# A change to a kernel

A Trainium2 kernel in raw Bass. Each change is traced through the code before it is run; then its result is given, and at the end why.

## The inputs

From the reference program:

~~~python
kernel_name = 'mk_xattn_ffn_d2_seqx_r4_99bfd0'
~~~

The reference program's inputs, by name, type and shape:

~~~text
x: float32 [8, 256, 256]
ctx_1024: float32 [8, 256, 256]
L0_xattn_in_proj_w: float32 [768, 256]
L0_xattn_in_proj_b: float32 [768]
L0_xattn_out_w: float32 [256, 256]
L0_xattn_out_b: float32 [256]
L0_ffn_router_w: float32 [16, 256]
L0_ffn_gate_up_w: float32 [16, 256, 512]
L0_ffn_down_w: float32 [16, 256, 256]
L0_ffn_shared_gate_w: float32 [512, 256]
L0_ffn_shared_up_w: float32 [512, 256]
L0_ffn_shared_down_w: float32 [256, 512]
L1_xattn_Wq: float32 [256, 256]
L1_xattn_bq: float32 [256]
L1_xattn_Wk: float32 [256, 256]
L1_xattn_bk: float32 [256]
L1_xattn_Wv: float32 [256, 256]
L1_xattn_bv: float32 [256]
L1_xattn_Wo: float32 [256, 256]
L1_xattn_bo: float32 [256]
L1_ffn_W_router: float32 [256, 8]
L1_ffn_b_router: float32 [8]
L1_ffn_W1: float32 [8, 256, 1024]
L1_ffn_b1: float32 [8, 1024]
L1_ffn_W2: float32 [8, 1024, 256]
L1_ffn_b2: float32 [8, 256]
~~~

## The kernel

This version passes the check below. Parts that the changes do not touch are left out, as marked.

~~~python
from contextlib import ExitStack
import concourse.bass as bass
from concourse import mybir
def xattn_moe_program(nc, a, out):
    F32, BF16, F16 = mybir.dt.float32, mybir.dt.bfloat16, mybir.dt.float16
    U32, I32 = mybir.dt.uint32, mybir.dt.int32
    ALU, ACT, AX = mybir.AluOpType, mybir.ActivationFunctionType, mybir.AxisListType
    ds = bass.ds
    P = 128
    N, D = a["x"].shape
    T = N // P
    KD = D // P
    TC = 4
    CW = TC * P
    NC = T // TC
# ... lines 16 to 26 left out
    KV = [1, 2]
# ... lines 28 to 34 left out
    UPW = [512, 1024]
    HK = [2, 8]
    WCOL = [KD * UPW[l] + HK[l] * D for l in range(2)]
    PIECES = 16
    PER = [PIECES // e for e in NE]
# ... lines 40 to 43 left out
    assert all(s * P >= 2 * N + (e - 1) * (P - 1) for s, e in zip(NS, NE)) and NS[0] % T == 0
    STEPS = lambda n: [1 << i for i in range((n - 1).bit_length())]
    ctx = ExitStack()
    with ctx:
        def sb(name, shape, dt=F32):
            return ctx.enter_context(nc.sbuf_tensor(name, shape, dt))
        def sem(name):
            return ctx.enter_context(nc.semaphore(name))
# ... lines 52 to 54 left out
        xn_d = [dram(f"xn_d{l}", (N, D), F32) for l in range(2)]
        ranked_d = dram("ranked_d", (RANKED + 2 * N, D), F32)
        sum_d = dram("sum_d", (N + P, D), F32)
        x_res = sb("x_res", [P, T, D])
        consts = sb("consts", list(a["consts"].shape))
        ident, ltri, ones = consts[:, 0:P], consts[:, P:2 * P], consts[:, 2 * P:3 * P]
        iota_e = consts[:, 3 * P:3 * P + 16]
        iota_c = consts[:, 3 * P + 16:3 * P + 32]
        iota_s = consts[:, 3 * P + 32:3 * P + 32 + 48]
        arena = sb("arena", [P, 38656])
        k_stack, q_stack = (arena[:, w:w + 8192].bitcast(F16).rearrange("p (h t) -> p h t", h=H // 2) for w in (0, 8192))
# ... lines 66 to 79 stand in the diff
                   for w, S in zip(INV_AT, NS)]
        y_got = [arena[:, w:w + 2 * TC * D].rearrange("p (i t d) -> p i t d", i=2, t=TC) for w in (20480, 22528, 33024, 36608)]
        probs = [arena2[:, 1024 * i:1024 * (i + 1)] for i in range(4)]
        sh_hid = [arena2[:, 2048 * u:2048 * (u + 1)].rearrange("p (m t) -> p m t", m=SHB) for u in range(2)]
        v_all = arena3[:, 0:T * H * V1].rearrange("p (t h c) -> p t h c", t=T, h=H)
        xnT_all = arena3[:, 0:KD * N].rearrange("p (k t) -> p k t", k=KD)
# ... lines 86 to 105 left out
        xn = [xn_buf[:, 1024 * u:1024 * (u + 1)].rearrange("p (t d) -> p t d", t=TC) for u in range(2)]
        xnT = [xnT_buf[:, 1024 * u:1024 * (u + 1)].rearrange("p (k t) -> p k t", k=KD) for u in range(2)]
        sh_gate, sh_up = (xn_buf[:, 1024 * u:1024 * (u + 1)].rearrange("p (k n) -> p k n", k=KD) for u in range(2))
# ... lines 109 to 126 stand in the diff
        bqk_raw, bqk = sb("bqk_raw", [P, 2, KD]), sb("bqk", [P, 2, KD])
        far = arena4[0:16, 3072:3584].bitcast(F16)
        stats = sb("stats", [P, TC, 6])
        mean_var = sb("mean_var", [P, TC, 2])
        var_eps, std, rstd = (sb(n, [P, TC]) for n in ("var_eps", "std", "rstd"))
        neg_max = [sb(f"neg_max{u}", [P, H]) for u in range(2)]
        neg_maxT = sb("neg_maxT", [H, P], F16)
        att_raw = arena[:, 20480:20992]
        inv_den = sb("inv_den", [P, H, 1])
        logits = sb("logits", [P, T, 16])
# ... lines 137 to 143 stand in the diff
        slot_f = sb("slot_f", [P, 2, T])
        slot = sb("slot", [P, 2, T], I32)
        le2 = [scratch[l][:, (T * 6 + 16) * NE[l]:(T * 6 + 16 + NS[l]) * NE[l]].rearrange("p (s e) -> p s e", e=NE[l]) for l in range(2)]
# ... lines 147 to 162 left out
        bank = ctx.enter_context(nc.psum_tensor("bank", [P, 8, 512], F32))
        trT = bank[:, 0:2]
        kP, vP, qP = bank[:, 2:4], bank[:, 4:6], bank[:, 6:8]
        mx = [bank[:, 0], bank[:, 1]]
        sc = [bank[:, 2:4], bank[:, 4:6]]
        attP, misc = bank[:, 6], bank[:, 7]
        spare = bank[:, 4]
        rP = [bank[:, 6], bank[:, 7]]
        trR = bank[:, 4:6]
        posP, cntP = bank[:, 4], bank[:, 5]
        invP, gateP = cntP, posP
        sgP, suP = [bank[:, 0], bank[:, 1]], [bank[:, 2], bank[:, 3]]
        sdP = bank[:, 6:8]
        lowP = [bank[:, 0:2], bank[:, 2:4]]
        upP = [bank[:, 2 * u:2 * u + 2] for u in range(2)]
        yP = [bank[:, 4 + u, 0:D] for u in range(2)]
        rowsTP = [bank[:, 6 + u, 0:D] for u in range(2)]
        once = {n: sem(n) for n in ("consts_in", "ones_set", "far_set", "far_in", "w_in", "wqk_in", "wqk_ready", "gates_ready", "cnt_mm", "iota_ready", "bias_step", "sum_in", "out_stored")}
        x_in = [sem(f"x_in{c}") for c in range(min(NC, 2))]
        def block_sems(l):
            names = """var_ready sd_ready xn_ready bo_added k_mm v_mm tr_mm q_mm k_hi xT_ready q_hi
                kparts_ready qparts_ready v_ready chunk_step
                max_mm max_read nmt_mm nm_ready shift_in sc_mm exp_done pv_mm raw_ready ott_mm norm_step
                norm_done at_mm atT_ready op_mm x_att
                r_mm lg_ready xn_kept
                step routed
                w_hi w_lo xt_mm rows_hi rowsT_ready up_mm hid_a hidT_ready dn_mm y_ready x_ffn""".split()
            s = {n: sem(f"{n}_{l}") for n in names}
            s["k_in"], s["q_in"] = ([sem(f"{n}_in{u}_{l}") for u in range(2)] for n in "kq")
# ... lines 192 to 197 left out
            s["w_staged"] = {u: sem(f"w_staged_{u}_{l}") for u in ("a b x t w ahead".split() if l else range(3))}
# ... lines 199 to 202 left out
        B = [block_sems(l) for l in range(2)]
# ... lines 204 to 211 left out
        def low_done(eng, q):
            if q in SPLIT:
                eng.wait_ge(B[1]["half_low"], 2 * (SPLIT.index(q) + 1))
            else:
                eng.wait_ge(B[1]["w_lo"], BY_DVE.index(q) + 1)
        def after(eng, s, count):
            if not (isinstance(count, int) and count <= 0):
                eng.wait_ge(s, count)
# ... lines 220 to 258 left out
        def stacked(eng, s_in, c):
            for u in range(2):
                if c >= u:
                    eng.wait_ge(s_in[u], ((c - u) // 2 + 1) * STACKS * 16)
# ... lines 263 to 268 left out
        def load_piece0(queue, q):
            first, e = KD * UPW[0], ORDER[0][q]
            queue.dma_start(staged[0][q][:, 0:first].rearrange("p (k n) -> p k n", k=KD),
                            a["exp_up0"][e].rearrange("(k p) n -> p k n", p=P)).then_inc(B[0]["w_staged"][q % 3], 16)
            queue.dma_start(staged[0][q][:, first:WCOL[0]].rearrange("p (k n) -> p k n", k=HK[0]),
                            a["exp_dn0"][e].rearrange("(k p) n -> p k n", p=P)).then_inc(B[0]["w_staged"][q % 3], 16)
# ... lines 275 to 290 left out
        by_token = lambda x, c: x.rearrange("(t p) d -> p t d", p=P)[:, c * TC:(c + 1) * TC]
        block = ctx.enter_context(nc.Block())
        @block.sync
        def _(sp):
# ... lines 295 to 311 left out
            def keys(l, c):
                s = B[l]
                sp.wait_ge(s["kparts_ready"], c + 1)
                stack(sp, k_stack, k_parts[c % 2], c, 1, s["k_in"][c % 2])
            def queries(l, c):
                s = B[l]
                sp.wait_ge(s["qparts_ready"], c + 1)
                stack(sp, q_stack, q_parts[c % 2], c, 0, s["q_in"][c % 2])
            def attend(l):
                s = B[l]
                if l == 0:
                    for i in range(T):
# ... lines 324 to 338 left out
                        if i >= T - FIRST0:
                            sp.wait_ge(s["w_lo"], i - T + FIRST0 + 1)
                            load_piece0(sp, i - T + FIRST0 + 3)
                else:
                    for i in range(T):
# ... lines 344 to 351 left out
                            queries(1, 3)
                        if i == 5:
# ... lines 354 to 361 stand in the diff
                    sp.wait_ge(s["w_lo"], q - 2)
# ... lines 363 to 380 stand in the diff
                def step(i, u):
                    e = sp.value_load(expert[0:1, ds(i, 1)], min_val=0, max_val=NE[1] - 1)
# ... lines 383 to 391 left out
            def load_results(lo, hi):
# ... lines 393 to 395 left out
                for c in range(lo, hi):
                    after(sp, s["gathered"][c % 2], c // 2 * 2 * 16)
                    for i in range(2):
                        sp.dma_start(y_got[c][:, i], by_token(ranked_d[RANKED + i * N:RANKED + (i + 1) * N], c)).then_inc(s["gathered"][c % 2], 16)
            def load_x(c):
                of_chunk = slice(c * TC, (c + 1) * TC)
                sp.dma_start(x_res[:, of_chunk], a["x"].rearrange("(t p) d -> p t d", p=P)[:, of_chunk]).then_inc(x_in[min(c, 1)], 16)
# ... lines 403 to 408 left out
            for l in range(2):
                project(l)
                attend(l)
                if l == 0:
                    load_weights0()
                    sp.wait_ge(B[0]["x_att"], T)
                    load_attention_weights(sp, 1)
# ... lines 416 to 422 stand in the diff
                sp.wait_ge(B[1]["y_stored"][u], (NS[1] + 1 - u) // 2 * 16)
            sp.dma_start(out[0:N // 2].rearrange("(p r) d -> p (r d)", p=P), sum_d[0:N // 2].rearrange("(p r) d -> p (r d)", p=P)).then_inc(once["out_stored"], 16)
            sp.wait_ge(once["out_stored"], 2 * 16)
        @block.tensor
        def _(pe):
            mm, tr = nc.tensor.matmul, nc.tensor.transpose
            def keep_running(to, n, cols):
                for _ in range(n):
                    mm(to[:, 0:cols], ident, consts[:, 0:cols], start=True, stop=True)
            def project(l):
# ... lines 433 to 444 left out
                def turn_tokens(c, u):
                    if l == 0 and c == NC - 1:
                        pe.wait_ge(s["xT_ready"], c)
                        keep_running(trT[:, 0], 3, 3 * P)
                    pe.wait_ge(s["xn_ready"], c + 1)
                    after(pe, s["xT_ready"], c)
                    for t in range(TC):
                        for k in range(KD):
                            last = tr(trT[:, k, t * P:(t + 1) * P], xn[u][:, t, k * P:(k + 1) * P], ident)
                    last.then_inc(s["tr_mm"], 1)
                def values(c):
                    after(pe, s["v_ready"], c)
                    for t in range(TC):
# ... lines 458 to 470 left out
                def output_bias():
                    pe.wait_ge(once["w_in"], (l + 1) * W_IN)
                    for k in range(KD):
                        last = tr(bank[:, 7, k * P:(k + 1) * P], bvo[:, 0, k * P:(k + 1) * P], ident)
# ... lines 475 to 479 left out
                if l == 0:
                    pe.wait_ge(once["consts_in"], 16)
                    mm(bank[:, 6, 0:P], ones, ltri, start=True, stop=True)
                    mm(bank[:, 7, 0:1], ltri, ones[:, 0:1], start=True, stop=True).then_inc(once["cnt_mm"], 1)
# ... lines 484 to 522 left out
            def first_maxima(l, lo, hi):
                s, KW = B[l], KV[l]
# ... lines 525 to 540 left out
            def turn_first(l):
# ... lines 542 to 545 left out
                tr(mx[0][0:H, 0:P], neg_max[0][:], ident).then_inc(s["nmt_mm"], 1)
            def attend(l):
                s = B[l]
                KW = KV[l]
# ... lines 550 to 571 left out
                def turn_maxima(i, u):
                    pe.wait_ge(s["max_read"], (i + 1) * NM)
                    after(pe, s["x_att"], i - 2)
                    tr(misc[0:H, 0:P], neg_max[u][:], ident).then_inc(s["nmt_mm"], 1)
                def scores(i, p):
# ... lines 577 to 586 left out
                    last.then_inc(s["sc_mm"], 1)
                def values(i, u, half):
                    if half == 0:
                        after(pe, s["raw_ready"], i)
                    pe.wait_ge(s["exp_done"], i * NP + (half + 1) * KW)
# ... lines 592 to 599 left out
                def turn_back(i):
# ... lines 601 to 603 left out
                    for g in range(4):
                        last = tr(misc[:, g * P:(g + 1) * P], att_raw[:, g * P:(g + 1) * P], ident)
                    last.then_inc(s["ott_mm"], 1)
                def turn_attention(i):
                    pe.wait_ge(s["norm_done"], i + 1)
                    for k in range(KD):
                        last = tr(misc[:, k * P:(k + 1) * P], att[:, k * P:(k + 1) * P], ident)
# ... lines 611 to 616 left out
                def step(i, u):
# ... lines 618 to 620 left out
                    for p in range(NP):
# ... lines 622 to 624 left out
                        if first:
                            keep_running(attP, 1, 2 * P)
                        if p == 0 and isinstance(i, int) and 13 <= i < 13 + (1 if l else FIRST0):
                            keep_running(spare, 2, 2 * P)
# ... lines 629 to 652 left out
            def turn_normal(l, c):
                s = B[l]
                pe.wait_ge(s["xn_ready"], NC + c + 1)
# ... lines 656 to 662 stand in the diff
                def score(c, u):
                    if l:
                        keep_running(bank[:, 2], 2, 2 * P)
                    pe.wait_ge(s["xT_ready"], NC + c + 1)
                    after(pe, s["lg_ready"], c - 1)
                    if c == 1:
                        pe.wait_ge(s["x_att"], T)
                    for t in range(TC):
# ... lines 671 to 680 left out
            def dispatch(l):
                s, E = B[l], NE[l]
                hot = hots[l][2]
                pe.wait_ge(s["routed"], 2)
                mm(posP[:, 0:T * E], ltri, hot[:, 0:T * E], start=True, stop=True)
                mm(cntP[:, 0:T * E], ones, hot[:, 0:T * E], start=True, stop=True).then_inc(once["cnt_mm"], 1)
            def take_high(q, half):
                s, n = B[1], 2 * SPLIT.index(q) + half
                pe.wait_ge(s["w_hi"], q + 1)
                after(pe, s["half_low"], n - 1)
                high = wts[1][:, ORDER[1][q] * 2]
                for b in range(2):
                    cols = slice((2 * half + b) * 512, (2 * half + b + 1) * 512)
                    mm(lowP[half][:, b], ident, staged1[q][:, cols], start=True, stop=False)
                    last = mm(lowP[half][:, b], minus[:], high[:, cols], start=False, stop=True)
                last.then_inc(s["half_mm"], 1)
            def invert(l):
# ... lines 698 to 718 stand in the diff
                if c == 0 and m == 0:
                    pe.wait_ge(sh["w_in"], 3 * 16)
                after(pe, sh["hid"], c * SHB + m - 1)
# ... lines 722 to 727 left out
            def shared_down(c, u):
# ... lines 729 to 732 left out
                for t in range(TC):
# ... lines 734 to 737 left out
            def experts(l):
                s, S = B[l], NS[l]
                UB, KW = UPW[l] // P, HK[l]
# ... lines 741 to 746 left out
                pe.wait_ge(s["routed"], 7 if l else 5)
# ... lines 748 to 782 left out
                def turn_rows(i, u):
                    for k in range(KD):
                        last = tr(rowsTP[u][:, k * P:(k + 1) * P], rows[l][u][:, k * P:(k + 1) * P], ident)
# ... lines 786 to 792 left out
                n_first, n_second = UB * len(PASSES) * KD, KW * len(PASSES)
# ... lines 794 to 832 left out
                loaded = []
                for i in range(2):
                    may_turn(i, i)
# ... lines 836 to 842 stand in the diff
                    pe.wait_ge(s["w_lo"], PIECES)
                may_multiply(0)
                first_alone(experts_of(0, 1)[0], 0)
# ... lines 846 to 856 left out
            for l in range(2):
# ... lines 858 to 871 left out
                else:
                    take_high(4, 0)
# ... lines 874 to 877 left out
        def _(act):
            fn = nc.scalar.activation
            def project(l):
# ... lines 881 to 884 left out
                def keys(c):
                    act.wait_ge(s["k_mm"], c + 1)
                    after(act, s["k_in"][c % 2], c // 2 * STACKS * 16)
# ... lines 888 to 908 left out
                def output_bias():
                    act.wait_ge(once["bias_step"], l * 5 + 1)
                    fn(att[:], bank[:, 7, 0:D], ACT.Copy).then_inc(once["bias_step"], 1)
# ... lines 912 to 955 left out
            def attend(l):
                s = B[l]
                KW = KV[l]
                NP = 2 * KW
                def step(i, u):
                    first = isinstance(i, int) and i == 0
                    for p in range(NP):
                        half = p // KW
                        act.wait_ge(s["sc_mm"], i * NP + p + 1)
# ... lines 965 to 989 left out
            def route(l):
                s = B[l]
                def turned(c, u):
                    act.wait_ge(s["tr_mm"], NC + c + 1)
                    if l == 0:
                        fn(xnT_all[:, :, c * CW:(c + 1) * CW], trR, ACT.Copy).then_inc(s["xT_ready"], 1)
                    else:
                        after(act, s["r_mm"], c - 1)
                        fn(xnT[u], trR, ACT.Copy).then_inc(s["xT_ready"], 1)
                for c in range(NC):
# ... lines 1000 to 1003 left out
                    if l:
                        if c < EARLY1 - 1:
                            cut_high(1, c + 1)
                    elif c:
                        shared_gate(0, c - 1)
            def make_gates(l):
                s = B[l]
                act.wait_ge(s["routed"], 1)
                if l == 0:
                    fn(gates[:], top[:, :, 0:2], ACT.Sigmoid).then_inc(once["gates_ready"], 1)
                else:
                    fn(gap[:], gap[:], ACT.Exp).then_inc(once["gates_ready"], 1)
# ... lines 1016 to 1019 left out
            def shared():
                behind = {2: [2, 3], 3: [4], 4: [5], 6: [6], 7: [7], 8: [8, 9], 10: [10], 12: [11, 12], 13: [13], 14: [14], 15: [15]}
                for g in range(2, NC * SHB):
                    if g > 2:
                        shared_gate(g // SHB, g % SHB)
                    for q in behind.get(g, []):
                        if ORDER[0][q] == 10:
                            act.wait_ge(B[0]["xn_kept"], NC * 16)
                        if ORDER[0][q] == INV_AT[0] // PCOL[0]:
                            act.wait_ge(once["cnt_mm"], INVERTED[0])
                        cut_high(0, q)
                    if g == 2:
                        make_gates(0)
            def cut_high(l, q):
                s = B[l]
# ... lines 1035 to 1041 stand in the diff
                act.wait_ge(s["half_mm"], n + 1)
# ... lines 1043 to 1074 stand in the diff
                after(act, s["up_mm"], 2 * (i - 1))
                fn(rowsT[l][u][0].rearrange("p k t -> p (k t)"), rowsTP[u], ACT.Copy).then_inc(s["rows_hi"], 1)
            def experts0():
# ... lines 1078 to 1124 left out
            act.dma_start(out[N // 2:N].rearrange("(p r) d -> p (r d)", p=P), sum_d[N // 2:N].rearrange("(p r) d -> p (r d)", p=P)).then_inc(once["out_stored"], 16)
        @block.vector
        def _(dve):
# ... lines 1128 to 1145 left out
            def project(l):
# ... lines 1147 to 1168 left out
                def output_bias():
                    dve.wait_ge(once["bias_step"], l * 5 + 3)
                    v.tensor_tensor(bvo[:, 1], bank[:, 6, 0:D], bvo[:, 1], ALU.add).then_inc(once["bias_step"], 1)
# ... lines 1172 to 1200 left out
            def first_maxima(l, lo, hi):
                s, KW = B[l], KV[l]
# ... lines 1203 to 1207 left out
            def keep_first(l):
                dve.wait_ge(B[l]["nmt_mm"], 1)
                v.tensor_scalar(neg_maxT[:], mx[0][0:H, 0:P], 1 / SHIFT, None, ALU.mult).then_inc(B[l]["nm_ready"], 1)
            def attend(l):
                s = B[l]
                KW = KV[l]
# ... lines 1214 to 1221 left out
                def keep_maxima(i):
                    dve.wait_ge(s["nmt_mm"], i + 1)
                    after(dve, s["shift_in"], i * 2 * 16)
                    v.tensor_scalar(neg_maxT[:], misc[0:H, 0:P], 1 / SHIFT, None, ALU.mult).then_inc(s["nm_ready"], 1)
                def divide(i):
# ... lines 1227 to 1231 left out
                    v.tensor_tensor(att[:].rearrange("p (h d) -> p h d", h=H), sums[:, :, 0:HD],
                                    inv_den[:].to_broadcast([P, H, HD]), ALU.mult).then_inc(s["norm_done"], 1)
                def add(i):
                    dve.wait_ge(s["op_mm"], i + 1)
                    x = x_res[:, ds(i, 1)].rearrange("p o d -> p (o d)")
                    v.tensor_tensor(x, misc[:, 0:D], x, ALU.add).then_inc(s["x_att"], 1)
                chain = routing[l]
                def step(i, u):
# ... lines 1240 to 1246 left out
                    if left > 1:
                        maxima(i + 2, u, SPREAD[l][1], SPREAD[l][2 * KW + 1])
# ... lines 1249 to 1252 left out
                    if left > 1:
                        maxima(i + 2, u, SPREAD[l][2 * KW + 1], NM)
# ... lines 1255 to 1260 left out
                    if isinstance(i, int) and 12 <= i < 12 + (1 if l else FIRST0):
                        cut_low(l, i - 12)
# ... lines 1263 to 1267 left out
                        chain.then(last)
                        v.tensor_scalar(early_var, early_mean_var[:, :, 1], EPS, None, ALU.add).then_inc(s["var_ready"], 1)
                    if left == 0:
# ... lines 1271 to 1276 stand in the diff
                                divide(T - 1)
                def measure(to, i):
                    dve.wait_ge(s["x_att"], i + 1)
# ... lines 1280 to 1286 stand in the diff
                add(T - 1)
                measure(stats[:, 2], T - 2)
                measure(stats[:, 3], T - 1)
                chain.n += 2
                dve.wait_ge(chain.sem, chain.start + chain.n)
                for t in range(TC):
# ... lines 1293 to 1298 left out
            def route(l):
                s, E = B[l], NE[l]
                chain = routing[l]
                def step(c, u):
                    if l:
                        if c < EARLY1 - 1:
                            cut_low(1, c + 1)
# ... lines 1306 to 1308 left out
                    v.tensor_tensor(logits[:, ds(c * TC, TC), 0:E], rP[u][:, 0:TC * E].rearrange("p (t e) -> p t e", t=TC),
                                    router_b[:, 0:E].rearrange("p (o e) -> p o e", o=1).to_broadcast([P, TC, E]),
                                    ALU.add).then_inc(s["lg_ready"], 1)
                    dve.wait_ge(s["lg_ready"], c + 1)
                    for t in range(c * TC, (c + 1) * TC):
                        last = v.max(top[:, t], logits[:, t, 0:E])
                    chain.then(last)
                    for t in range(c * TC, (c + 1) * TC):
# ... lines 1317 to 1319 left out
            def dispatch(l):
# ... lines 1321 to 1328 left out
                dve.wait_ge(s["xn_kept"], NC * 16)
                if l == 0:
                    chain.then(v.tensor_copy(idx_f[:, 0], top_i[:, :, 0:1]))
                    v.tensor_copy(idx_f[:, 1], top_i[:, :, 1:2]).then_inc(s["routed"], 1)
                    dve.wait_ge(s["routed"], 1)
                else:
                    chain.then(v.tensor_copy(idx_f[:, 0], top_i[:, :, 0:1]))
                    chain.then(v.tensor_copy(idx_f[:, 1], top_i[:, :, 1:2]))
                    v.tensor_tensor(gap[:], top[:, :, 1], top[:, :, 0], ALU.subtract).then_inc(s["routed"], 1)
                v.tensor_tensor(h1, over_t(iota_e[:, 0:E]), idx_f[:, 0].to_broadcast([P, T, E]), ALU.is_equal)
                chain.then(v.tensor_tensor(h2, over_t(iota_e[:, 0:E]), idx_f[:, 1].to_broadcast([P, T, E]), ALU.is_equal))
                v.tensor_tensor(ha, h1, h2, ALU.add).then_inc(s["routed"], 1)
                if l == 0:
                    cut_low(0, 2)
                    cut_low(0, 3)
# ... lines 1344 to 1351 stand in the diff
                for d in STEPS(T):
                    v.tensor_copy(dst[:, 0:d], src[:, 0:d])
                    chain.then(v.tensor_tensor(dst[:, d:T], src[:, d:T], src[:, 0:T - d], ALU.add))
                    src, dst = dst, (r1 if dst is r0 else r0)
                run, other = src, dst
                if l == 0:
                    cut_low(0, 5)
# ... lines 1359 to 1375 left out
                for k in range(1, QUAD + 2):
                    chain.then(v.scalar_tensor_tensor(out=packed_f[:, 0:S - k], in0=exp_f[:, k:S], scalar=float(E ** k),
                                                      in1=packed_f[:, 0:S - k], op0=ALU.mult, op1=ALU.add))
                chain.then(v.tensor_copy(packed[:, 0:S], packed_f[:, 0:S]))
                if l == 0:
                    shared_hidden(1, 1)
                    cut_low(0, 6)
                    shared_hidden(1, 2)
                    cut_low(0, 7)
                    shared_hidden(1, 3)
                chain.then(v.tensor_tensor(base[:, 0:E], end[:, 0:E], tiles_e[:, 0:E], ALU.subtract))
                chain.then(v.tensor_scalar(base[:, 0:E], base[:, 0:E], float(P), None, ALU.mult))
                chain.then(v.tensor_tensor(other, run, cn, ALU.subtract))
                chain.then(v.tensor_tensor(other, other, over_t(base[:, 0:E]), ALU.add))
                chain.then(v.tensor_tensor(other, posP[:, 0:T * E].rearrange("p (t e) -> p t e", t=T), other, ALU.add))
                for i, h in enumerate((h1, h2)):
                    chain.then(v.tensor_tensor(cn, h, other, ALU.mult))
                    chain.then(v.reduce_sum(slot_f[:, i], cn, axis=AX.X))
# ... lines 1394 to 1400 stand in the diff
                    chain.then(v.reciprocal(gates[:, :, 0], slot_f[:, 0]))
                    chain.then(v.tensor_tensor(gates[:, :, 1], gates[:, :, 0], gap[:], ALU.mult))
# ... lines 1403 to 1405 left out
                    chain.then(v.tensor_tensor(two[:, :, :, 1], by_rank, two[:, :, :, 0], ALU.subtract))
                    inverse_values(1, gate_two).then_inc(s["routed"], 1)
                    cut_low(1, 11)
                    dve.wait_ge(once["cnt_mm"], GATED)
                    v.reduce_sum(slot_gate[:, 0:S], gateP[:, 0:2 * S].rearrange("p (v s) -> p s v", v=2), axis=AX.X).then_inc(s["routed"], 1)
            def inverse_values(l, values):
                n, S = 2 * T, NS[l]
                return v.tensor_tensor(inv_two[l], inv_one[l].rearrange("p i (o s) -> p i o s", o=1).to_broadcast([P, n, 2, S]),
                                       values[:].rearrange("p i (v o) -> p i v o", o=1).to_broadcast([P, n, 2, S]), ALU.mult)
            def inverse(l):
                s, chain, n, S = B[l], own[l], 2 * T, NS[l]
                dve.wait_ge(s["routed"], 3)
# ... lines 1418 to 1424 left out
                if l == 0:
                    shared_hidden(2, 0)
                    cut_low(0, 8)
                    cut_low(0, 9)
# ... lines 1429 to 1433 left out
                    cut_low(0, 10)
# ... lines 1435 to 1440 left out
                inverse_values(l, inv_val).then_inc(s["routed"], 1)
            def inverse_read(l):
# ... lines 1443 to 1445 left out
                if l:
                    v.tensor_scalar(pad[0][:, 0:S], tile_of, 0.0, pcol[:], ALU.is_equal, ALU.mult)
                    v.tensor_scalar(pad[1][:, 0:S], tile_of, 0.0, float(N), ALU.is_equal, ALU.mult)
                else:
                    chain.then(v.tensor_scalar(pad[1][:, 0:S], tile_of, 0.0, None, ALU.is_equal))
                    v.tensor_tensor(pad[0][:, 0:S], pad[1][:, 0:S], slot_no[:, 0:S], ALU.mult)
# ... lines 1452 to 1458 left out
                last.then_inc(s["routed"], 1)
            def shared_hidden(c, m):
# ... lines 1461 to 1464 left out
                v.tensor_tensor(sh_hid[c % 2][:, m], suP[m % 2], sh_act[:, (m % 2) * 512:(m % 2 + 1) * 512], ALU.mult).then_inc(sh["hid"], 1)
# ... lines 1466 to 1469 left out
            def cut_low(l, q):
                s = B[l]
                dve.wait_ge(s["w_hi"], q + 1)
                high, low = (wts[l][:, ds(ORDER[l][q] * 2 + part, 1)].rearrange("p o c -> p (o c)") for part in range(2))
                v.scalar_tensor_tensor(out=low, in0=staged[l][q], scalar=WS, in1=high, op0=ALU.mult, op1=ALU.subtract).then_inc(s["w_lo"], 1)
            def row_parts(l, i, u):
                s = B[l]
                dve.wait_ge(s["rows_hi"], i + 1)
                v.tensor_tensor(rowsT[l][u][1].rearrange("p k t -> p (k t)"), rowsTP[u], rowsT[l][u][0].rearrange("p k t -> p (k t)"),
                                ALU.subtract).then_inc(s["rowsT_ready"], 1)
            def hidden_parts(l, h, dst, count):
                s = B[l]
                v.tensor_copy(dst[0], h).then_inc(s["hidT_ready"], 1)
                dve.wait_ge(s["hidT_ready"], 2 * count + 1)
                v.tensor_tensor(dst[1], h, dst[0], ALU.subtract).then_inc(s["hidT_ready"], 1)
            def keep_result(l, i, w):
# ... lines 1486 to 1488 left out
                if l == 0:
                    v.tensor_scalar(y_rows[w], yP[u], 1 / (WS * HS[0]), None, ALU.mult).then_inc(s["y_ready"], 1)
                else:
                    dve.wait_ge(s["b2_in"][u], (i // 2 + 1) * 16)
                    v.scalar_tensor_tensor(out=y_rows[u], in0=yP[u], scalar=1 / (WS * HS[1]), in1=b2_row[u],
                                           op0=ALU.mult, op1=ALU.add).then_inc(s["y_step"], 1)
                    dve.wait_ge(s["y_step"], i + 1)
                    v.tensor_scalar(y_rows[u], y_rows[u], slot_gate[:, ds(i, 1)], None, ALU.mult).then_inc(s["y_ready"], 1)
            def experts(l):
                s, S = B[l], NS[l]
                def hidden0(i, u):
# ... lines 1500 to 1502 left out
                    v.scalar_tensor_tensor(out=hid[:, 0:D], in0=upP[u][:, 1, 0:D], scalar=HS[0] / WS, in1=gate_act[u],
                                           op0=ALU.mult, op1=ALU.mult).then_inc(s["hid_v"], 1)
# ... lines 1505 to 1531 left out
            def combine(l, g):
# ... lines 1533 to 1536 left out
                for i in range(2):
                    for t in range(g * T // GROUPS, (g + 1) * T // GROUPS):
                        last = v.scalar_tensor_tensor(out=x_res[:, t], in0=y_got[g][:, i, t - g * TC], scalar=gates[:, t, i:i + 1],
                                                      in1=x_res[:, t], op0=ALU.mult, op1=ALU.add)
# ... lines 1541 to 1546 left out
            v.tensor_scalar(minus[:], ident, -1 / WS, None, ALU.mult)
            dve.wait_ge(once["cnt_mm"], 1)
            v.tensor_copy(iota_b[:], bank[:, 6, 0:P]).then_inc(once["iota_ready"], 1)
            v.tensor_copy(pcol[:], bank[:, 7, 0:1]).then_inc(once["iota_ready"], 1)
# ... lines 1551 to 1553 left out
            v.tensor_scalar(slot_no[:], iota_b[:, 0:48], float(P), pcol[:], ALU.mult, ALU.add).then_inc(once["iota_ready"], 1)
            dve.wait_ge(once["iota_ready"], 5)
            for l in range(2):
# ... lines 1557 to 1560 left out
                if l == 0:
                    inverse(0)
                    cut_low(0, 11)
                    shared_add(2)
                    cut_low(0, 12)
                    inverse_read(0)
                    shared_hidden(3, 1)
                    cut_low(0, 13)
                    shared_hidden(3, 2)
                    cut_low(0, 14)
                    shared_hidden(3, 3)
                    cut_low(0, 15)
                    shared_add(3)
                else:
                    for q in range(13, PIECES):
                        cut_low(1, q)
                experts(l)
        @block.gpsimd
        def _(pool):
            pool.memset(far, SHIFT).then_inc(once["far_set"], 1)
            for l in range(2):
# ... lines 1582 to 1585 left out
                pool.wait_ge(s["qparts_ready"], NC)
                def add_bias(c, u):
                    pool.wait_ge(s["xn_ready"], c + 1)
# ... lines 1589 to 1602 stand in the diff
                if l:
                    pool.wait_ge(once["sum_in"], (NC + 1) * 16)
                if l == 0:
                    pool.wait_ge(s["w_lo"], 14)
                def get(i):
                    after(pool, s["xt_mm"], i - 1)
                    pool.indirect_dma_start(rows[l][i % 2], None, xn_d[l],
                                            bass.IndirectOffsetOnAxis(ap=get_i[:, i:i + 1], axis=0)).then_inc(s["rows_in"][i % 2], 16)
                def put(i):
# ... lines 1612 to 1615 left out
                    else:
                        after(pool, s["y_stored"][1 - i % 2], (i + 1) // 2 * 16)
                        pool.indirect_dma_start(sum_d, to, y_rows[i % 2], None, compute_op=ALU.add).then_inc(s["y_stored"][i % 2], 16)
# ... lines 1619 to 1670 left out
~~~

## The check

Each version is built for the chip and then run in the instruction-level simulator with its race detector on. The run must end, and the outputs must be finite and agree with the reference within bounds. A version can fail by a data race, a semaphore race, a deadlock, NaN or inf, wrong values, a read of memory that it has not written, or a refusal by the build. The simulator fills memory that was never written with NaN and refuses most reads of bytes that still belong to an earlier tile.

## Change 1, to the kernel above

~~~diff
--- before.py
+++ after.py
@@ -66,14 +66,14 @@
         k_parts, q_parts = ([arena[:, w + 1024 * u:w + 1024 * (u + 1)].bitcast(F16).rearrange("p (s m t) -> p s m t", s=PARTS, m=KD)
                              for u in range(2)] for w in (16384, 18432))
         arena2, arena3, arena4 = arena[:, 24576:28672], arena[:, 28672:33024], arena[:, 33024:38656]
-        xn_all = [arena[:, 16384 + 1024 * c:17408 + 1024 * c].rearrange("p (t d) -> p t d", t=TC) for c in range(NC)]
+        xn_all = [[arena[:, w + 1024 * c:w + 1024 * (c + 1)].rearrange("p (t d) -> p t d", t=TC) for c in range(NC)] for w in (16384, 12288)]
         EARLY = (NC - 1) * TC
         early_stats = arena[:, 20992:20992 + 6 * EARLY].rearrange("p (t n) -> p t n", n=6)
         early_mean_var = arena[:, 21088:21088 + 2 * EARLY].rearrange("p (t n) -> p t n", n=2)
         early_var, early_std, early_rstd = (arena[:, 21120 + 16 * i:21120 + 16 * i + EARLY] for i in range(3))
         wts_bytes = arena[:, :].bitcast(mybir.dt.uint8)
         wts = [arena[:, 0:PIECES * PCOL[l]].bitcast(F16).rearrange("p (q c) -> p q c", c=PCOL[l]) for l in range(2)]
-        INV_AT = [16896, 18432]
+        INV_AT = [16896, 8192]
         inv_col = [arena[:, w:w + 2048].bitcast(F16).rearrange("p (i b) -> p i b", b=P) for w in INV_AT]
         inv_one = [arena[:, w + 2048:w + 2048 + T * S].bitcast(F16).rearrange("p (i s) -> p i s", s=S) for w, S in zip(INV_AT, NS)]
         inv_two = [arena[:, w + 2048 + T * S:w + 2048 + 3 * T * S].bitcast(F16).rearrange("p (i v s) -> p i v s", v=2, s=S)
@@ -109,18 +109,18 @@
         sh_down = xnT_buf[:, 0:1024].rearrange("p (k n) -> p k n", k=SHB)
         place = lambda l, q: arena[:, q * PCOL[l]:(q + 1) * PCOL[l]]
         FIRST0 = 2
-        ORDER = [[(q - FIRST0) % PIECES for q in range(PIECES)], [11, 0, 1, 2, 3, 4, 5, 6, 7, 12, 15, 14, 13, 8, 9, 10]]
+        ORDER = [[(q - FIRST0) % PIECES for q in range(PIECES)], [11, 0, 1, 2, 3, 10, 12, 6, 8, 15, 9, 13, 7, 14, 4, 5]]
         staged0 = [arena4[:, 1536 * ((q + 2) % 3):1536 * ((q + 2) % 3 + 1)] for q in range(PIECES)]
         raw_a, raw_b = arena4[:, 0:2048], arena4[:, 2048:4096]
         att_w = sb("att_w", [P, 4, KD, D])
         wv, wo = att_w[:, 2], att_w[:, 3]
-        STAGE1 = "a b x a ahead w ahead b ahead x a t w b x a".split()
+        STAGE1 = "a b x a p8 p9 w p15 b x p14 a t w x b".split()
+        LANDED1 = "a b x a t w w ahead b x ahead a t w x b".split()
         stages1 = {"a": raw_a, "b": raw_b, "x": xn_buf[:], "t": xnT_buf[:], "w": att_w[:].rearrange("p w k d -> p (w k d)")}
-        AHEAD1 = [q for q in range(PIECES) if STAGE1[q] == "ahead"]
-        staged1 = [place(1, 15 - AHEAD1.index(q)) if q in AHEAD1 else stages1[STAGE1[q]] for q in range(PIECES)]
+        staged1 = [place(1, int(e[1:])) if e[0] == "p" else stages1[e] for e in STAGE1]
         staged = [staged0, staged1]
         EARLY1 = 4
-        SPLIT = [4, 6, 7, 8, 9, 12]
+        SPLIT = [4, 5, 6, 7, 8, 10, 12]
         BY_DVE = [q for q in range(PIECES) if q not in SPLIT]
         wqk = arena4[:, 2048:3072].rearrange("p (w k d) -> p w k d", w=2, k=KD)
         wq, wk = wqk[:, 0], wqk[:, 1]
@@ -137,7 +137,7 @@
         top = sb("top", [P, T, 8])
         top_i = sb("top_i", [P, T, 8], U32)
         idx_f = sb("idx_f", [P, 2, T, 1])
-        scratch = [arena[:, 16896:19456], arena[:, 16384:18432]]
+        scratch = [arena[:, 16896:19456], arena[:, 14336:16384]]
         hots = [[scratch[l][:, T * NE[l] * i:T * NE[l] * (i + 1)] for i in range(6)] for l in range(2)]
         over2 = [scratch[l][:, T * NE[l] * 6:(T * 6 + 16) * NE[l]].rearrange("p (e c) -> p e c", c=16) for l in range(2)]
         tiles_e, end0, end1, base = (sb(n, [P, 16]) for n in ("tiles_e", "end0", "end1", "base"))
@@ -354,8 +354,8 @@
                             sp.wait_ge(B[0]["x_ffn"], T)
                             sp.wait_ge(s["q_mm"], NC)
                             load_weights1(0)
-                        if i in (7, 9, 14):
-                            load_weights1(1 + (7, 9, 14).index(i))
+                        if i in (7, 9, 10, 11, 14):
+                            load_weights1({7: 1, 9: 2, 10: 4, 11: 5, 14: 3}[i])
             def load_weights0():
                 s = B[0]
                 for q in range(3 + FIRST0, PIECES):
@@ -363,18 +363,23 @@
                     load_piece0(sp, q)
             def load_weights1(q):
                 s = B[1]
-                if q == AHEAD1[0]:
+                if STAGE1[q] == "p8":
+                    stacked(sp, s["k_in"], NC - 1)
+                    stacked(sp, s["q_in"], NC - 1)
+                if STAGE1[q] in ("p14", "p15"):
                     sp.wait_ge(s["pv_mm"], 2 * T)
                 if STAGE1[q] == "t":
                     sp.wait_ge(s["r_mm"], NC)
-                if STAGE1[q] == "w" and "w" not in STAGE1[:q]:
+                if STAGE1[q] == "w":
                     sp.wait_ge(s["op_mm"], T)
-                if STAGE1[q] != "ahead" and STAGE1[q] in STAGE1[:q]:
+                if STAGE1[q] in STAGE1[:q]:
                     low_done(sp, max(e for e in range(q) if STAGE1[e] == STAGE1[q]))
+                if LANDED1[q] != "ahead" and LANDED1[q] in LANDED1[:q]:
+                    sp.wait_ge(s["w_staged"][LANDED1[q]], 16 * LANDED1[:q].count(LANDED1[q]))
                 r = ORDER[1][q]
                 w, k = (a["exp_up1"], KD) if r % 2 == 0 else (a["exp_dn1"], HK[1])
                 sp.dma_start(staged[1][q].rearrange("p (k n) -> p k n", k=k),
-                             w[r // 2].rearrange("(k p) n -> p k n", p=P)).then_inc(s["w_staged"][STAGE1[q]], 16)
+                             w[r // 2].rearrange("(k p) n -> p k n", p=P)).then_inc(s["w_staged"][LANDED1[q]], 16)
             def load_biases():
                 s, S = B[1], NS[1]
                 sp.wait_ge(s["routed"], 3)
@@ -416,7 +421,7 @@
                     sp.wait_ge(sh["d_mm"], NC)
                     load_context(1, 0, NC)
                 else:
-                    for q in (4, 6, 8, 5, 7, 9, 10, 11, 12, 13, 15, 14):
+                    for q in (7, 6, 8, 9, 10, 11, 12, 13, 14, 15):
                         load_weights1(q)
                     load_biases()
             for u in range(2):
@@ -656,7 +661,7 @@
                 pe.wait_ge(s["xT_ready"], NC + c)
                 for t in range(TC):
                     for k in range(KD):
-                        last = tr(trR[:, k, t * P:(t + 1) * P], xn_all[c][:, t, k * P:(k + 1) * P], ident)
+                        last = tr(trR[:, k, t * P:(t + 1) * P], xn_all[l][c][:, t, k * P:(k + 1) * P], ident)
                 last.then_inc(s["tr_mm"], 1)
             def route(l):
                 s, E = B[l], NE[l]
@@ -698,21 +703,23 @@
                 s, S = B[l], NS[l]
                 if l:
                     take_high(4, 1)
-                    for q in (6, 7, 8):
+                    for q in (5, 6, 7):
                         take_high(q, 0)
                         take_high(q, 1)
-                    take_high(9, 0)
+                    take_high(8, 0)
                 pe.wait_ge(s["routed"], 4)
                 for i in range(2 * T):
                     last = mm(invP[:, 0:2 * S], inv_col[l][:, i], inv_two[l][:, i].rearrange("p v s -> p (v s)"), start=i == 0, stop=i == 2 * T - 1)
                 last.then_inc(once["cnt_mm"], 1)
                 if l:
-                    take_high(9, 1)
-                    take_high(12, 0)
+                    take_high(8, 1)
+                    take_high(10, 0)
+                    take_high(10, 1)
                     pe.wait_ge(s["routed"], 6)
                     for i in range(2 * T):
                         last = mm(gateP[:, 0:2 * S], inv_col[l][:, i], inv_two[l][:, i].rearrange("p v s -> p (v s)"), start=i == 0, stop=i == 2 * T - 1)
                     last.then_inc(once["cnt_mm"], 1)
+                    take_high(12, 0)
                     take_high(12, 1)
             def shared_up(c, m):
                 s = B[0]
@@ -836,7 +843,7 @@
                     turn_rows(i, i)
                 if l:
                     low_done(pe, PIECES - 2)
-                    keep_running(bank[:, 0], 3, 3 * P)
+                    keep_running(bank[:, 4], 3, 3 * P)
                     low_done(pe, SPLIT[-1])
                     low_done(pe, PIECES - 1)
                 else:
@@ -1035,7 +1042,7 @@
                 if l == 0:
                     act.wait_ge(s["w_staged"][q % 3], (q // 3 + 1) * 32)
                 else:
-                    act.wait_ge(s["w_staged"][STAGE1[q]], 16 * (len(AHEAD1) if q in AHEAD1 else STAGE1[:q + 1].count(STAGE1[q])))
+                    act.wait_ge(s["w_staged"][LANDED1[q]], 16 * (LANDED1.count("ahead") if LANDED1[q] == "ahead" else LANDED1[:q + 1].count(LANDED1[q])))
                 fn(wts[l][:, ds(ORDER[l][q] * 2, 1)].rearrange("p o c -> p (o c)"), staged[l][q], ACT.Copy, scale=WS).then_inc(s["w_hi"], 1)
             def keep_low(q, half):
                 s, n = B[1], 2 * SPLIT.index(q) + half
@@ -1043,32 +1050,37 @@
                 low = wts[1][:, ORDER[1][q] * 2 + 1, half * 1024:(half + 1) * 1024]
                 fn(low.rearrange("p (b c) -> p b c", b=2), lowP[half], ACT.Copy, scale=WS).then_inc(s["half_low"], 1)
             def cut_rest1():
+                s = B[1]
                 cut_high(1, 4)
                 cut_high(1, 5)
                 keep_low(4, 0)
                 cut_high(1, 6)
                 keep_low(4, 1)
+                keep_low(5, 0)
+                act.wait_ge(s["xn_kept"], NC * 16)
                 cut_high(1, 7)
+                keep_low(5, 1)
                 keep_low(6, 0)
+                cut_high(1, 8)
                 keep_low(6, 1)
-                cut_high(1, 8)
-                make_gates(1)
                 keep_low(7, 0)
                 keep_low(7, 1)
                 cut_high(1, 9)
                 keep_low(8, 0)
+                cut_high(1, 10)
+                make_gates(1)
+                cut_high(1, 11)
                 keep_low(8, 1)
-                cut_high(1, 10)
-                keep_low(9, 0)
-                cut_high(1, 11)
+                act.wait_ge(s["routed"], 4)
                 cut_high(1, 12)
-                keep_low(9, 1)
-                keep_low(12, 0)
+                keep_low(10, 0)
+                keep_low(10, 1)
+                cut_high(1, 13)
                 act.wait_ge(once["cnt_mm"], GATED)
-                cut_high(1, 13)
-                keep_low(12, 1)
                 cut_high(1, 14)
                 cut_high(1, 15)
+                keep_low(12, 0)
+                keep_low(12, 1)
             def row_parts(l, i, u):
                 s = B[l]
                 act.wait_ge(s["xt_mm"], i + 1)
@@ -1271,6 +1283,8 @@
                         chain.n += 1
                         dve.wait_ge(s["sd_ready"], NC + 1)
                         chain.then(v.reciprocal(early_rstd, early_std))
+                        if l:
+                            dve.wait_ge(s["sc_mm"], T * 2 * KW)
                         for c in range(NC - 1):
                             apply(c, early_mean_var[:, c * TC:(c + 1) * TC], early_rstd[:, c * TC:(c + 1) * TC])
                             if c == 0:
@@ -1280,7 +1294,7 @@
                     v.bn_stats(to, x_res[:, ds(i, 1)].rearrange("p o d -> p (o d)")).then_inc(chain.sem, 1)
                 def apply(c, of, r):
                     for t in range(TC):
-                        last = v.tensor_scalar(xn_all[c][:, t], x_res[:, c * TC + t], of[:, t, 0:1], r[:, t:t + 1], ALU.subtract, ALU.mult)
+                        last = v.tensor_scalar(xn_all[l][c][:, t], x_res[:, c * TC + t], of[:, t, 0:1], r[:, t:t + 1], ALU.subtract, ALU.mult)
                     last.then_inc(s["xn_ready"], 1)
                 maxima(1, 1, 0, NM)
                 in_all_pairs(dve, T, step, 2)
@@ -1344,8 +1358,6 @@
                     shared_hidden(0, 3)
                     cut_low(0, 4)
                     shared_hidden(1, 0)
-                else:
-                    cut_low(1, 5)
                 dve.wait_ge(once["cnt_mm"], COUNTED[l])
                 chain.then(v.tensor_copy(cn, cntP[:, 0:T * E].rearrange("p (t e) -> p t e", t=T)))
                 src, dst = cn, r0
@@ -1394,7 +1406,7 @@
                 v.tensor_copy(slot[:], slot_f[:]).then_inc(s["routed"], 1)
                 if l == 1:
                     inverse(1)
-                    cut_low(1, 10)
+                    cut_low(1, 9)
                     inverse_read(1)
                     dve.wait_ge(once["gates_ready"], l + 1)
                     chain.then(v.tensor_scalar(slot_f[:, 0], gap[:], 1.0, None, ALU.add))
@@ -1589,14 +1601,18 @@
                     x = x_res[:, ds(c * TC, TC)]
                     pool.tensor_tensor(x, x, bvo[:, 1:2].to_broadcast([P, TC, D]), ALU.add).then_inc(s["bo_added"], 1)
                 in_pairs(pool, NC, add_bias)
+                def keep_sum(c):
+                    pool.wait_ge(s["x_att"], (c + 1) * TC)
+                    pool.dma_start(by_token(sum_d[0:N], c), x_res[:, c * TC:(c + 1) * TC]).then_inc(once["sum_in"], 16)
+                if l:
+                    for c in range(NC - 1):
+                        keep_sum(c)
+                    pool.dma_start(sum_d[N:N + P, :], x_res[:, 0]).then_inc(once["sum_in"], 16)
                 for c in range(NC):
                     pool.wait_ge(s["xn_ready"], NC + c + 1)
-                    pool.dma_start(by_token(xn_d[l], c), xn_all[c]).then_inc(s["xn_kept"], 16)
+                    pool.dma_start(by_token(xn_d[l], c), xn_all[l][c]).then_inc(s["xn_kept"], 16)
                 if l:
-                    pool.wait_ge(s["x_att"], T)
-                    for c in range(NC):
-                        pool.dma_start(by_token(sum_d[0:N], c), x_res[:, c * TC:(c + 1) * TC]).then_inc(once["sum_in"], 16)
-                    pool.dma_start(sum_d[N:N + P, :], x_res[:, 0]).then_inc(once["sum_in"], 16)
+                    keep_sum(NC - 1)
                 S = NS[l]
                 pool.wait_ge(s["xn_kept"], NC * 16)
                 pool.wait_ge(s["routed"], 5)
~~~

### Trace

1. Hunks in order.
- `xn_all` is indexed by layer: words 16384 for layer 0, 12288 for layer 1. `INV_AT[1]` goes from 18432 to 8192.
- `ORDER[1]`, `STAGE1`, the new `LANDED1`, `staged1` and `SPLIT` change. Staging places are p8, p9, p14, p15.
- `scratch[1]` moves to 14336.
- SP issues q4 and q5 at i=10, 11. `load_weights1` has new waits, and the tail order is 7, 6, 8..15.
- PE: `turn_normal` is indexed, `invert` is reordered, and `keep_running` goes to bank 4.
- ACT: `cut_high` wait and `cut_rest1` order. DVE: wait on `sc_mm`, `cut_low(1, 5)` removed, 10 becomes 9. Pool: `keep_sum` is moved up.

2. Geometry. `WCOL[1]` with KD=2, D=256 is 2·1024+8·256=4096, so a piece is 2048 words and r occupies [2048r, 2048r+2048). The new order 11,0,1,2,3,10,12,6,8,15,9,13,7,14,4,5 names each of 0..15 once. p8=16384, p9=18432, p14=28672, p15=30720.

3. Does the inverse fit under `xn_all[1]`? NC=4 and T=16. The printed bound gives 4096+889=4985 rows, so S is at least 39. For S=40 the span is 8192+2048+48·40=12160, below 12288. The exact `NS[1]` is left out; 42 would still fit at 12256.

4. `xn_all[1]` lies on the upper half of `q_stack` (8192..16384). Could DVE overwrite queries still to be read? The new `dve.wait_ge(s["sc_mm"], T * 2 * KW)` is 64, and PE increments `sc_mm` NP=4 times per tile, so it needs every score. Matmuls complete in order, so earlier maximum matmuls are done too. A cycle would need scores of tile 15 to wait on DVE work after this point; the printed later work in `attend` is `apply`, `divide(T - 1)`, `add(T - 1)`, the last two `measure` calls and the `bn_aggr` loop, and scores precede values of that tile. The interleaving of PE's step is partly left out, but no printed edge makes a cycle.

5. `scratch[1]` covers chunks 2 and 3 of `xn_all[1]`. The hot matrices are written after `dve.wait_ge(s["xn_kept"], NC * 16)`, and the transposes finished before the last `lg_ready`. The overlay is ordered.

6. Staging at i=10 into p8 and at i=11 into p9 covers `k_parts` and `q_parts`. `stacked(..., NC - 1)` waits on both slots for 2·STACKS·16 of `k_in` and `q_in`, so all stacking DMAs have read. SP itself waits for both before q4, and q5 follows on SP. p14 and p15 overlay `v_all`; `pv_mm` at 2T closes that.

7. Shared landing semaphores. t carries q4, q12; w carries q5, q6, q13; ahead carries q7, q10. q6 waits w≥16, q13 w≥32, q12 t≥16, q11 a≥32. ACT waits 16 for q5, 32 for q6, 48 for q13. For ahead it waits for 32, the total of both loads, so no partial completion can satisfy it. The keys exist in `w_staged`.

8. Reuse of a stage buffer. q8 (b) waits low of 1, q9 (x) of 2, q11 (a) of 3, q13 (w) of 6, q14 (x) of 9, q15 (b) of 8. `BY_DVE` is 0,1,2,3,9,11,13,14,15, and DVE cuts 0, then 1–3 in `route`, 9, 11, then 13–15: the same order, so `w_lo` counts are right. `low_done(9)` is 5 and `low_done(8)` is 10 halves.

9. Cuts landing on staged places. q8 goes to r8, where q4 was staged: `keep_low(4, 1)` comes first on ACT and waits for PE's read. q10 goes to r9 over q5: `keep_low(5, 1)` is earlier. q9 goes to r15 over q7: `keep_low(7, 1)` is earlier. q13 goes to r14 over q10: `keep_low(10, 1)` is earlier.

10. Cuts landing on live data. q5 to r10 covers `att_raw` and the early statistics; ACT has passed the last transposed chunk, which follows all `apply` calls. q7 to r6 covers chunks 0 and 1, guarded by the `xn_kept` wait. q14 and q15 go to r4 and r5, the inverse; `cnt_mm` at GATED precedes both.

11. q12 to r7 covers `scratch[1]` after `routed` 4 only, earlier than the GATED guard the scratch piece had. Counting: 1 gap, 2 `ha`, 3 `slot`, 4 `inverse_values`. Does DVE use scratch after 4? The hots and `other` are consumed before `slot`. In layer 0 the inverse starts at the same word 16896 as `scratch[0]`, so shared code cannot rely on those first words afterwards. Homes of `two` and `gate_two` are left out, and nothing printed puts them in scratch.

12. Half order. PE takes 4,5,6,7,8_0, inverse, 8_1,10, gate, 12; ACT keeps 4,5,6,7,8,10,12 in halves, matching `SPLIT`. Before `routed` 4, PE needs cut 8, whose load needs only `w_lo` 2. 8_1 has n=9 and needs `half_low` 8, which is `keep_low(7, 1)`. ACT blocks at `keep_low(8, 1)` until PE has done the inverse, which needs DVE alone. `cut_low(1, 11)` needs `w_hi` 12; cut 11 stands before that block. 10_1 needs `half_low` 10, from `keep_low(8, 1)`. GATED needs `routed` 6, before which DVE needs `gates_ready`, raised by `make_gates(1)` ahead of the block. q14's load needs cut_low 9, q15's needs `keep_low(8, 1)`: both precede. No cycle appears.

13. Bank 4 in `keep_running`. `gateP` is bank 4, read by DVE's `reduce_sum`, which raises `routed` to 7; PE waits `routed` 7 at the start of `experts`. Bank 0 may still be read by `keep_low(12, 0)`, now the late step, so the move fits; `low_done(SPLIT[-1])`=14 halves precedes use of `upP`.

14. Pool. Each `keep_sum` waits `x_att` (c+1)·4; four chunks plus the pad give 80, equal to `(NC + 1) * 16`. `x_res[:, 0]` is final after chunk 0. The later `xn_kept` DMAs do not hold up anything Pool waits for.

15. Weighing. The riskiest new accesses are `xn_all[1]` over `q_stack`, closed by the `sc_mm` wait, and q12 over scratch, closed by `routed` 4 so far as printed. Remaining doubt is in left-out homes of buffers, bias loads and PE's step. The forecast is that the version passes.

Verdict before the run: it passes the check (chance of passing: 82 in 100).

### Result

The version passed the check.

## Why change 1 passed

A near version failed with a data race:

~~~text
PsumBankConflict: PSUM bank conflict (core 0): PE WRITE(bank) and the earlier Activation READ(bank) both use PSUM bank 0, partitions 0-31, and nothing orders them: the earlier instruction is Activation instruction #409 and engine PE is only synchronized with Activation instructions through #407.
Prior Instruction I-9183 : ACT Activation wait:S[half_mm_1]>=13 out=[dt.float16@arena_set+30720:[[77312, 128], [1, 1024]]] in=[dt.float32@bank_set:[[4096, 128], [1, 1024]], 0, 64, 0] func=ActivationFunctionType.Copy  update:S[half_low_1]++1
[cut]
~~~

From that version to this one:

~~~diff
--- before.py
+++ after.py
@@ -844,5 +844,5 @@
                 if l:
                     low_done(pe, PIECES - 2)
-                    keep_running(bank[:, 0], 3, 3 * P)
+                    keep_running(bank[:, 4], 3, 3 * P)
                     low_done(pe, SPLIT[-1])
                     low_done(pe, PIECES - 1)
~~~

The easiest place to break was the filler matmul in PE's `experts`. The wait directly in front of it is `low_done(pe, PIECES - 2)`, which waits for `w_lo` 8. DVE's cut of q14 stands behind `w_hi` 15, so PE is ordered after ACT's `cut_high(1, 14)` and nothing later.

The change puts `keep_low(12, 0)` after `cut_high(1, 15)`. It reads `lowP[0]`, banks 0 and 1.

In the near version the filler wrote `bank[:, 0]`. The message shows an ACT Copy waiting for `half_mm_1` 13, which is n = 12, so `keep_low(12, 0)`. It is #409, with PE synchronized through #407, likely `cut_high(1, 14)`.

Before the change `keep_low(12, 0)` preceded `cut_high(1, 13)`, so the `w_hi` chain covered it.

`keep_running(bank[:, 4], 3, 3 * P)` avoids that read. Bank 4 was last read as `gateP` by the `reduce_sum` that makes `routed` 7, and `pe.wait_ge(s["routed"], 7 if l else 5)` comes first. `low_done(pe, SPLIT[-1])`, 14 halves, then guards banks 0 to 3 before `upP`.

The message gives the deciding rule: an unordered PE write and ACT read of one bank fail. The Trainium skill's PSUM page agrees per bank and quadrant, and says the chip raises an error instead of stalling. This kernel on a chip: not run.

The trace in hindsight. Step 13 decided it: it named `keep_low(12, 0)`, bank 0, `routed` 7 and the 14 halves, all correct. Step 15 then named other accesses as riskiest, though the near version broke in step 13's place.

Step 14 is false in "do not hold up anything Pool waits for". Pool itself waits for `xn_kept` at `NC * 16`, 64, and `dve.wait_ge(s["xn_kept"], NC * 16)` stands before every increment of layer 1's `routed`. No cycle follows, since nothing printed makes `x_att` wait for `xn_kept`.

Step 12 is incomplete in "needs only `w_lo` 2". `cut_high(1, 7)`, ahead of cut 8 on ACT, waits for both `ahead` loads, and SP issues q10's behind q9's, which needs `w_lo` 3. DVE makes that cut in `route`, before `dispatch`, so no cycle follows there either.

Steps 3, 4 and 11 rested partly on left-out lines: the exact `NS[1]`, PE's step, and the homes of `two` and `gate_two`. The pass settles those doubts for the simulated run, without showing the unseen lines.

To carry over. When a PSUM evacuation is moved later on its engine, recheck each other engine that uses that bank: the wait in front of it may cover only instructions that now precede the evacuation. Filler matmuls whose result nobody reads count as PSUM writes.
